# A change to a kernel

A Trainium2 kernel in raw Bass. Each change is traced through the code before it is run; then its result is given, and at the end why.

## The inputs

From the reference program:

~~~python
kernel_name = 'mk_conv_seq_d2_conv_nchw64_685f7f'
~~~

The reference program's inputs, by name, type and shape:

~~~text
x: float32 [32, 64, 56, 56]
L0_conv_W2: float32 [8, 8, 36]
L0_conv_b2: float32 [64]
L0_conv_W3: float32 [8, 8, 120]
L0_conv_b3: float32 [64]
L0_conv_beta2: float32 [1, 64, 1, 1]
L0_conv_beta3: float32 [1, 64, 1, 1]
L1_conv_w_inside: float32 [64, 64, 1, 1]
L1_conv_gamma1: float32 [64]
L1_conv_beta1: float32 [64]
L1_conv_mean1: float32 [64]
L1_conv_var1: float32 [64]
L1_conv_w_dw: float32 [64, 1, 3, 3]
L1_conv_gamma2: float32 [64]
L1_conv_beta2: float32 [64]
L1_conv_mean2: float32 [64]
L1_conv_var2: float32 [64]
~~~

## The kernel

This version passes the check below.

~~~python
from contextlib import ExitStack
import numpy as np
import concourse.bass as bass
import concourse.mybir as mybir
F32 = mybir.dt.float32
F32R = mybir.dt.float32r
ALU = mybir.AluOpType
ACT = mybir.ActivationFunctionType
AX = mybir.AxisListType
C, H, W = 64, 56, 56
HW = H * W
G, CPG = 8, 8
EPS = 1e-5
NCH = 7
LAG_T, LAG_U, LAG_R, LAG_Y = 2, 2, 4, 4
CH = HW // NCH
NT = 25
KEYS = [128] * 24 + [64]
MAIN = 3072
PIECE = MAIN // 2
BUDGET = 4400
BETWEEN = 500
REM = HW - MAIN
GROUPS = [range(a, b) for a, b in ((0, 4), (4, 8), (8, 12), (12, 16), (16, 19), (19, 22), (22, 25))]
BATCHES = [range(0, 7), range(7, 13), range(13, 19), range(19, 25)]
RING = 10
QC = 392
HALF = 1536
def group_of(t):
    return next(g for g, r in enumerate(GROUPS) if t in r)
def batch_of(t):
    return next(b for b, r in enumerate(BATCHES) if t in r)
class Fill:
    def __init__(self, kind, n, i, j, step):
        self.kind, self.n, self.i, self.j, self.step = kind, n, i, j, step
        if kind in "gr":
            self.ops = [(t, 0) for t in BATCHES[i]]
            self.cost = 115 if kind == "g" else 35
        elif kind == "o":
            self.ops = [(t, h) for t in GROUPS[i] for h in range(2)]
            self.cost = 348
        else:
            self.ops = [(t, q) for t in GROUPS[i] for q in range(4)]
            self.cost = 179
def plan(n_img, budget, between):
    pre = []
    for n in range(n_img):
        for b, r in enumerate(BATCHES):
            pre.append(Fill("r", n, b, 0, NT * n + r[0] - 3))
            pre.append(Fill("g", n, b, 0, -3 if n == 0 else NT * (n - 1) + 10 + 3 * b))
    pre.sort(key=lambda f: f.step)
    main = []
    for n in range(n_img):
        for g, r in enumerate(GROUPS):
            step = NT * n + r[-1] + 3
            main += [Fill("o", n, g, p, step) for p in range(4)]
            main += [Fill("z", n, g, i, step) for i in range(2)]
    steps, fills, ended = {}, [], {}
    s, cur, at = -3, None, 0
    while pre or main or cur:
        left, todo = budget, ([], [])
        while left > 0 or s < 0:
            if cur is None:
                if pre and pre[0].step <= s:
                    cur = pre.pop(0)
                elif main and main[0].step <= s:
                    cur = main.pop(0)
                else:
                    break
                fills.append(cur)
                at = 0
            part = int(left <= budget - between)
            todo[part].append((len(fills) - 1, at))
            left -= cur.cost
            at += 1
            if at == len(cur.ops):
                ended[len(fills) - 1] = s + 0.5 * part
                cur = None
        steps[s] = todo
        s += 1
    return steps, fills, ended, s
def build(nc, a, out, n_img):
    x = a["x"].rearrange("n c h w -> n c (h w)")
    yd = nc.dram_tensor("yd", (n_img, C, HW), F32, kind="Internal").ap()
    hld = nc.dram_tensor("hld", (n_img, 2, 32, HW), F32, kind="Internal").ap()
    layer0(nc, a, x, yd, hld, n_img)
    attention(nc, a, yd, hld, out.rearrange("n c h w -> n c (h w)"), n_img)
def layer0(nc, a, x, yd, hld, n_img):
    ctx = ExitStack()
    with ctx:
        def sb(name, shape, dt=F32):
            return ctx.enter_context(nc.sbuf_tensor("l0_" + name, shape, dt))
        def sem(name):
            return ctx.enter_context(nc.semaphore("l0_" + name))
        X2 = [sb(f"X2{i}", [128, HW]) for i in range(2)]
        X4 = [sb(f"X4{i}", [128, HW]) for i in range(2)]
        YO = [sb(f"YO{i}", [128, HW]) for i in range(2)]
        HO = sb("HO", [64, HW], F32R)
        LO = sb("LO", [64, HW], F32R)
        XX = [sb(f"XX{i}", [128, CH], F32R) for i in range(4)]
        XB = [sb(f"XB{i}", [128, CH]) for i in range(8)]
        P2 = [sb(f"P2{i}", [128, CH]) for i in range(4)]
        U = [sb(f"U{i}", [128, CH]) for i in range(4)]
        self_ = sb("self", [128, 8, 128])
        sel = sb("sel", [128, 8, 128], F32R)
        R = sb("R", [128, 32])
        alpha = sb("alpha", [128, 1])
        W3 = sb("W3", [128, 4, 128])
        W2 = sb("W2", [128, 4, 128])
        be3 = sb("be3", [128, 4, 128])
        be2 = sb("be2", [128, 4, 128])
        bias = sb("bias", [128, 4])
        bt = sb("bt", [128, 3])
        A = [ctx.enter_context(nc.psum_tensor(f"l0_A{i}", [128, 512], F32)) for i in range(3)]
        B = [ctx.enter_context(nc.psum_tensor(f"l0_B{i}", [128, 512], F32)) for i in range(2)]
        T = [ctx.enter_context(nc.psum_tensor(f"l0_T{i}", [128, 512], F32)) for i in range(2)]
        Y = ctx.enter_context(nc.psum_tensor("l0_Y", [128, 512], F32))
        s_c = sem("c")
        s_ld = [sem(f"ld{i}") for i in range(2)]
        s_st = [sem(f"st{i}") for i in range(2)]
        s_ms = sem("ms")
        v_w = sem("vw")
        v_wt = sem("vwt")
        p_ab = sem("pab")
        p_t = sem("pt")
        p_r = sem("pr")
        a_xb = sem("axb")
        a_h = sem("ah")
        a_hy = sem("ahy")
        g_l = sem("gl")
        g_ly = sem("gly")
        v_p2 = sem("vp2")
        v_u = sem("vu")
        v_y = sem("vy")
        NU = NCH * n_img
        NQ = 4 * NU
        def loaded(eng, n):
            eng.wait_ge(s_ld[n % 2], 96 * (n // 2 + 1))
        def stored(eng, n):
            eng.wait_ge(s_st[n % 2], 128 * (n // 2 + 1))
        def cols(u):
            return slice((u % NCH) * CH, (u % NCH + 1) * CH)
        block = ctx.enter_context(nc.Block())
        @block.sync
        def _(e):
            for dst, src in ((self_[:, :, :], a["sel"]), (W3[:, :, :], a["W3"]), (W2[:, :, :], a["W2"]),
                             (R[:, :], a["R"]), (alpha[:, :], a["alpha"]), (bias[:, :], a["bias"]),
                             (be3[:, :, :].rearrange("p m c -> p (m c)"), a["be3"].partition_broadcast(128)),
                             (be2[:, :, :].rearrange("p m c -> p (m c)"), a["be2"].partition_broadcast(128))):
                e.dma_start(dst, src).then_inc(s_c, 16)
            def load(n):
                b = n % 2
                if n >= 2:
                    e.wait_ge(g_l, NCH * (n - 1))
                    e.wait_ge(v_y, NCH * (n - 1))
                else:
                    e.wait_ge(s_ms, 2)
                for h in range(2):
                    e.dma_start(X2[b][64 * h:64 * h + 64, :], x[n]).then_inc(s_ld[b], 16)
                for m in range(4):
                    e.dma_start(X4[b][32 * m:32 * m + 16, :], x[n, 16 * m:16 * m + 16]).then_inc(s_ld[b], 16)
            load(0)
            if n_img > 1:
                load(1)
            for n in range(n_img):
                e.wait_ge(v_y, NCH * (n + 1))
                for m in range(4):
                    e.dma_start(yd[n, 16 * m:16 * m + 16], YO[n % 2][32 * m:32 * m + 16, :])\
                     .then_inc(s_st[n % 2], 16)
                if n + 2 < n_img:
                    load(n + 2)
                e.wait_ge(a_hy, NCH * (n + 1))
                e.wait_ge(g_ly, NCH * (n + 1))
                for part, t in enumerate((HO, LO)):
                    for m in range(2):
                        e.dma_start(hld[n, part, 16 * m:16 * m + 16], t[32 * m:32 * m + 16, :].bitcast(F32))\
                         .then_inc(s_st[n % 2], 16)
            for n in range(max(0, n_img - 2), n_img):
                stored(e, n)
        def low_y(e, u):
            n = u // NCH
            e.wait_ge(a_hy, u + 1)
            if u % NCH == 0 and n >= 1:
                stored(e, n - 1)
            e.tensor_tensor(LO[:, cols(u)], YO[n % 2][0:64, cols(u)], HO[:, cols(u)].bitcast(F32),
                            ALU.subtract).then_inc(g_ly, 1)
        @block.gpsimd
        def _(e):
            for i in range(2):
                e.memset(X4[i][:, :], 0.0).then_inc(s_ms, 1)
            def low_x(u):
                e.wait_ge(a_h, u + 1)
                e.tensor_tensor(XX[u % 4][64:128, :], X2[(u // NCH) % 2][64:128, cols(u)],
                                XX[u % 4][64:128, :].bitcast(F32), ALU.subtract).then_inc(g_l, 1)
            low_x(0)
            low_x(1)
            for u in range(NU):
                if u + 2 < NU:
                    low_x(u + 2)
                if u >= 1:
                    low_y(e, u - 1)
            low_y(e, NU - 1)
        @block.scalar
        def _(e):
            def high_x(u):
                if u % NCH == 0:
                    loaded(e, u // NCH)
                if u >= 4:
                    e.wait_ge(p_ab, 4 * (u - 3))
                e.activation(XX[u % 4][:, :], X2[(u // NCH) % 2][:, cols(u)], ACT.Copy).then_inc(a_h, 1)
            def high_y(u):
                n = u // NCH
                e.wait_ge(v_y, u + 1)
                if u % NCH == 0 and n >= 1:
                    stored(e, n - 1)
                e.activation(HO[:, cols(u)], YO[n % 2][0:64, cols(u)], ACT.Copy).then_inc(a_hy, 1)
            high_x(0)
            high_x(1)
            for q in range(NQ):
                u = q // 4
                e.wait_ge(p_ab, q + 1)
                if q >= 8:
                    e.wait_ge(v_u, q - 7)
                e.activation(XB[q % 8][:, :], B[q % 2][:, 0:CH], ACT.Copy).then_inc(a_xb, 1)
                if q % 4 == 1 and u + 2 < NU:
                    high_x(u + 2)
                if q % 4 == 3 and u >= 2:
                    high_y(u - 2)
            for u in range(max(0, NU - 2), NU):
                high_y(u)
        @block.vector
        def _(e):
            k = [0]
            def link(ins):
                ins.then_inc(v_w, 1)
                k[0] += 1
                e.wait_ge(v_w, k[0])
            e.wait_ge(s_c, 16 * 8)
            link(e.tensor_copy(sel[:, :, :], self_[:, :, :]))
            link(e.tensor_tensor(W3[:, :, :], W3[:, :, :], be3[:, :, :], ALU.mult))
            link(e.tensor_scalar(W3[:, :, :], W3[:, :, :], 0.1, None, ALU.mult))
            link(e.tensor_tensor(W2[:, :, :], W2[:, :, :], be2[:, :, :], ALU.mult))
            link(e.tensor_tensor(W3[:, :, :], W3[:, :, :], W2[:, :, :], ALU.add))
            link(e.tensor_tensor(bt[:, 0:1], bias[:, 2:3], bias[:, 3:4], ALU.mult))
            link(e.tensor_scalar(bt[:, 1:2], bt[:, 0:1], 0.1, None, ALU.mult))
            link(e.tensor_tensor(bt[:, 2:3], bias[:, 0:1], bias[:, 1:2], ALU.mult))
            link(e.tensor_tensor(bt[:, 0:1], bt[:, 1:2], bt[:, 2:3], ALU.add))
            e.tensor_copy(bt[:, 1:2], bt[:, 0:1]).then_inc(v_wt, 1)
            e.wait_ge(v_wt, 1)
            def pairs(q):
                e.wait_ge(a_xb, q + 1)
                if q >= 4:
                    e.wait_ge(p_t, q - 3)
                e.scalar_tensor_tensor(out=P2[q % 4][:, :], in0=A[q % 3][:, 0:CH], scalar=alpha[:, 0:1],
                                       in1=XB[q % 8][:, :], op0=ALU.add, op1=ALU.mult).then_inc(v_p2, 1)
            def outer(q):
                e.wait_ge(p_t, q + 1)
                if q >= 4:
                    e.wait_ge(p_r, q - 3)
                e.tensor_tensor(U[q % 4][:, :], T[q % 2][:, 0:CH], XB[q % 8][:, :], ALU.mult).then_inc(v_u, 1)
            def close(u):
                n = u // NCH
                e.wait_ge(p_r, 4 * u + 4)
                if u % NCH == 0:
                    loaded(e, n)
                    if n >= 2:
                        stored(e, n - 2)
                        e.wait_ge(a_hy, NCH * (n - 1))
                        e.wait_ge(g_ly, NCH * (n - 1))
                e.scalar_tensor_tensor(out=YO[n % 2][:, cols(u)], in0=Y[:, 0:CH], scalar=bt[:, 0:1],
                                       in1=X4[n % 2][:, cols(u)], op0=ALU.add, op1=ALU.add).then_inc(v_y, 1)
            for i in range(NQ + LAG_Y):
                if i < NQ:
                    pairs(i)
                if 0 <= i - LAG_U < NQ:
                    outer(i - LAG_U)
                u, m = divmod(i - LAG_Y, 4)
                if m == 3 and 0 <= u < NU:
                    close(u)
        @block.tensor
        def _(e):
            for i in range(NQ + LAG_R):
                if i < NQ:
                    q, u, m = i, i // 4, i % 4
                    if q == 0:
                        e.wait_ge(v_wt, 1)
                    if m == 0:
                        e.wait_ge(g_l, u + 1)
                    if q >= 3:
                        e.wait_ge(v_p2, q - 2)
                    e.matmul(A[q % 3][:, 0:CH], sel[:, m, :], XX[u % 4][:, :], start=True, stop=True)
                    if q >= 2:
                        e.wait_ge(a_xb, q - 1)
                    e.matmul(B[q % 2][:, 0:CH], sel[:, 4 + m, :], XX[u % 4][:, :], start=True, stop=True)\
                     .then_inc(p_ab, 1)
                q = i - LAG_T
                if 0 <= q < NQ:
                    e.wait_ge(v_p2, q + 1)
                    if q >= 2:
                        e.wait_ge(v_u, q - 1)
                    e.matmul(T[q % 2][:, 0:CH], W3[:, q % 4, :], P2[q % 4][:, :], start=True, stop=True)\
                     .then_inc(p_t, 1)
                q = i - LAG_R
                if 0 <= q < NQ:
                    u, m = q // 4, q % 4
                    e.wait_ge(v_u, q + 1)
                    if m == 0 and u >= 1:
                        e.wait_ge(v_y, u)
                    e.matmul(Y[32 * m:32 * m + 32, 0:CH], R[:, :], U[q % 4][:, :], start=True, stop=True)\
                     .then_inc(p_r, 1)
def attention(nc, a, yd, hld, out, n_img):
    steps, fills, ended, s_end = plan(n_img, BUDGET, BETWEEN)
    total = NT * n_img
    index = {(f.kind, f.n, f.i, f.j): k for k, f in enumerate(fills)}
    ends = {}
    for k, s in ended.items():
        ends.setdefault(s, []).append(k)
    for n in range(n_img):
        for b, r in enumerate(BATCHES):
            assert ended[index["r", n, b, 0]] < NT * n + r[0]
            assert ended[index["g", n, b, 0]] < NT * n + 1
    for s in range(RING, total):
        n, t = divmod(s - RING, NT)
        assert ended[index["z", n, group_of(t), 1]] <= s
    ctx = ExitStack()
    with ctx:
        def sb(name, shape, dt=F32):
            return ctx.enter_context(nc.sbuf_tensor("at_" + name, shape, dt))
        def sem(name):
            return ctx.enter_context(nc.semaphore("at_" + name))
        ring = sb("ring", [128, RING, HW])
        THM = [sb(f"THM{i}", [128, HW], F32R) for i in range(2)]
        THS = sb("THS", [128, HW], F32R)
        YT = [sb(f"YT{i}", [65, 896]) for i in range(2)]
        GT = [sb(f"GT{i}", [128, NT, C]) for i in range(2)]
        SREM = sb("SREM", [128, 2, 7, REM])
        ACC = sb("ACC", [128, 4, QC])
        ZACC = sb("ZACC", [128, 2, QC])
        OUTB = sb("OUTB", [128, HW // 2])
        CIN = sb("CIN", [128, 30, 58])
        ZB = sb("ZB", [128, 30, 56])
        TMP = sb("TMP", [128, HW // 2])
        ZC = sb("ZC", [98, 32])
        MX = sb("MX", [128, 2 * NT, 3])
        NM = sb("NM", [128, 4])
        ZS = sb("ZS", [128, 4, 3])
        ZT = sb("ZT", [128, 4])
        RZ = sb("RZ", [128, 4])
        ones = sb("ones", [128, 32])
        WG = sb("WG", [65, C])
        bn1 = sb("bn1", [65, 5, C])
        bn2 = sb("bn2", [128, 5])
        bq = sb("bq", [128, 5])
        w9 = sb("w9", [128, 9])
        PS = ctx.enter_context(nc.psum_tensor("at_S", [128, MAIN], F32))
        AV = [ctx.enter_context(nc.psum_tensor(f"at_AV{i}", [128, 512], F32)) for i in range(2)]
        att = nc.dram_tensor("att", (2, C, HW), F32, kind="Internal").ap()
        zd = nc.dram_tensor("zd", (2, HW), F32, kind="Internal").ap()
        rzd = nc.dram_tensor("rzd", (2, HW), F32, kind="Internal").ap()
        s_c = sem("c")
        s_thm = [sem(f"thm{i}") for i in range(2)]
        s_ths = [sem(f"ths{i}") for i in range(2)]
        s_yt = [sem(f"yt{i}") for i in range(2)]
        s_acc = sem("acc")
        s_zc = sem("zc")
        s_rz = sem("rz")
        s_ep = sem("ep")
        s_out = sem("out")
        g_ms = sem("gms")
        g_w = sem("gw")
        g_done = sem("gdone")
        a_sq = sem("asq")
        v_w = sem("vw")
        v_wt = sem("vwt")
        v_ms = sem("vms")
        v_nm = sem("vnm")
        v_r = sem("vr")
        v_ev = sem("vev")
        v_rc = sem("vrc")
        pe_s = sem("pes")
        pe_f = sem("pef")
        a_p1 = sem("ap1")
        a_p2 = sem("ap2")
        block = ctx.enter_context(nc.Block())
        def ready_at(n):
            return ended[index["z", n, len(GROUPS) - 1, 1]]
        @block.sync
        def _(e):
            for dst, src in ((bn1[:, 0:4, :].rearrange("p a c -> p (a c)"), a["bn1"].partition_broadcast(65)),
                             (bn1[0:64, 4, :], a["wg"]), (bn2[:, 0:4], a["bn2"]), (w9[:, :], a["w9"])):
                e.dma_start(dst, src).then_inc(s_c, 16)
            e.wait_ge(g_ms, 3)
            def thm(n):
                if n >= 2:
                    e.wait_ge(pe_s, 2 * NT * (n - 1))
                for blk in range(4):
                    e.dma_start(THM[n % 2][32 * blk:32 * blk + 32, :].bitcast(F32), hld[n, blk % 2]).then_inc(s_thm[n % 2], 16)
            def ths(n, h):
                lo, hi = (0, HALF) if h == 0 else (HALF, HW)
                if n >= 1:
                    e.wait_ge(pe_s, 2 * (NT * (n - 1) + (12 if h == 0 else NT)))
                for blk in range(4):
                    e.dma_start(THS[32 * blk:32 * blk + 32, lo:hi].bitcast(F32), hld[n, blk // 2, :, lo:hi])\
                     .then_inc(s_ths[h], 16)
            def yt(n, b):
                k = 4 * n + b
                if k >= 2:
                    e.wait_ge(pe_f, index["g", (k - 2) // 4, (k - 2) % 4, 0] + 1)
                r = BATCHES[b]
                lo, hi = 128 * r[0], min(128 * (r[-1] + 1), HW)
                e.dma_start(YT[k % 2][0:64, 0:hi - lo], yd[n, :, lo:hi]).then_inc(s_yt[k % 2], 16)
            def acc_out(n, kind, i):
                e.wait_ge(v_ev, index[kind, n, len(GROUPS) - 1, i] + 1)
                if kind == "o":
                    for h in range(2):
                        q = 2 * i + h
                        e.dma_start(att[n % 2, :, QC * q:QC * q + QC], ACC[64 * h:64 * h + 64, i, :])\
                         .then_inc(s_acc, 16)
                else:
                    for j in range(4):
                        q = 4 * i + j
                        e.dma_start(zd[n % 2, QC * q:QC * q + QC].rearrange("(o q) -> o q", o=1),
                                    ZACC[32 * j:32 * j + 1, i, :]).then_inc(s_acc, 16)
            def z_in(n):
                e.wait_ge(s_acc, 256 * (n + 1))
                e.dma_start(ZC[:, :], zd[n % 2].rearrange("(p f) -> p f", f=32)).then_inc(s_zc, 16)
            def z_out(n):
                e.wait_ge(v_rc, n + 1)
                e.dma_start(rzd[n % 2].rearrange("(p f) -> p f", f=32), ZC[:, :]).then_inc(s_rz, 16)
                e.wait_ge(s_rz, 16 * (n + 1))
                if n >= 1:
                    e.wait_ge(g_done, n)
                    e.wait_ge(s_out, 32 * n)
                for h in range(2):
                    p = slice(64 * h, 64 * h + 64)
                    r0, r1, d0 = (0, 29, 1) if h == 0 else (27, 56, 0)
                    e.dma_start(ZB[p, d0:d0 + 29, :].rearrange("p r w -> p (r w)"),
                                rzd[n % 2, W * r0:W * r1].partition_broadcast(64)).then_inc(s_ep, 16)
                    e.dma_start(CIN[p, d0:d0 + 29, 1:57],
                                att[n % 2, :, W * r0:W * r1].rearrange("c (r w) -> c r w", w=W)).then_inc(s_ep, 16)
                    e.dma_start(OUTB[p, :], yd[n, :, HW // 2 * h:HW // 2 * (h + 1)]).then_inc(s_ep, 16)
            def store(n):
                e.wait_ge(g_done, n + 1)
                for h in range(2):
                    e.dma_start(out[n, :, HW // 2 * h:HW // 2 * (h + 1)], OUTB[64 * h:64 * h + 64, :])\
                     .then_inc(s_out, 16)
            todo = []
            for n in range(n_img):
                f = NT * n
                todo.append((f - NT + 0.2 if n >= 1 else -9, thm, (n,)))
                todo.append((f - NT + 13 if n >= 1 else -8, ths, (n, 0)))
                todo.append((f + 0.1 if n >= 1 else -7, ths, (n, 1)))
                for b in range(4):
                    k = index["g", n, b, 0]
                    todo.append((ended[k] - 5 + 0.01 * b if n >= 1 else -6 + 0.1 * b, yt, (n, b)))
                for kind, m in (("o", 4), ("z", 2)):
                    for i in range(m):
                        todo.append((ended[index[kind, n, len(GROUPS) - 1, i]] + 1, acc_out, (n, kind, i)))
                r = ready_at(n)
                todo.append((r + 1.5, z_in, (n,)))
                todo.append((r + 4, z_out, (n,)))
                todo.append((r + 15, store, (n,)))
            for _, f, args in sorted(todo, key=lambda v: v[0]):
                f(*args)
            e.wait_ge(s_out, 32 * n_img)
        @block.gpsimd
        def _(e):
            for t in (ones,):
                e.memset(t[:, :], 1.0).then_inc(g_ms, 1)
            e.memset(CIN[:, :, :], 0.0).then_inc(g_ms, 1)
            e.memset(ZB[:, :, :], 0.0).then_inc(g_ms, 1)
            k = [0]
            def link(ins):
                ins.then_inc(g_w, 1)
                k[0] += 1
                e.wait_ge(g_w, k[0])
            O3 = OUTB[:, :].rearrange("p (r w) -> p r w", w=W)
            T3 = TMP[:, :].rearrange("p (r w) -> p r w", w=W)
            e.wait_ge(v_wt, 1)
            for n in range(n_img):
                e.wait_ge(s_ep, 96 * (n + 1))
                link(e.tensor_tensor(CIN[:, :, 1:57], CIN[:, :, 1:57], ZB[:, :, :], ALU.mult))
                link(e.tensor_scalar(OUTB[:, :], OUTB[:, :], 1.0, bq[:, 4:5], ALU.mult, ALU.add))
                for i in range(3):
                    for j in range(3):
                        v = 3 * i + j
                        link(e.tensor_scalar(T3, CIN[:, i:i + 28, j:j + 56], w9[:, v:v + 1], 0.0,
                                             ALU.mult, ALU.add))
                        if v < 8:
                            link(e.tensor_tensor(O3, O3, T3, ALU.add))
                        else:
                            e.tensor_tensor(O3, O3, T3, ALU.add).then_inc(g_done, 1)
        @block.scalar
        def _(e):
            e.wait_ge(v_w, 2)
            e.activation(bn1[:, 3, :], bn1[:, 3, :], ACT.Sqrt).then_inc(a_sq, 1)
            e.activation(bn2[:, 3:4], bn2[:, 3:4], ACT.Sqrt).then_inc(a_sq, 1)
            def first(s):
                n, t = divmod(s, NT)
                k, i = KEYS[t], s % 4
                e.wait_ge(v_nm, s + 1)
                if s >= RING:
                    m, u = divmod(s - RING, NT)
                    e.wait_ge(pe_f, index["z", m, group_of(u), 1] + 1)
                b = batch_of(t)
                dst = ring[0:k, s % RING, :]
                for c, (lo, hi, src) in enumerate(((0, PIECE, PS[0:k, 0:PIECE]), (PIECE, MAIN, PS[0:k, PIECE:MAIN]),
                                                   (MAIN, HW, SREM[0:k, b % 2, t - BATCHES[b][0], :]))):
                    e.activation(dst[:, lo:hi], src, ACT.Exp, bias=NM[0:k, i:i + 1],
                                 accum_out=ZS[0:k, i, c:c + 1]).then_inc(a_p1, 1)
            def second(s):
                k, i = KEYS[s % NT], s % 4
                e.wait_ge(v_r, s + 1)
                v = ring[0:k, s % RING, :]
                e.activation(v, v, ACT.Exp, scale=RZ[0:k, i:i + 1]).then_inc(a_p2, 1)
            for s in range(total + 1):
                if s < total:
                    first(s)
                if s >= 1:
                    second(s - 1)
        @block.vector
        def _(e):
            k = [0]
            def link(ins):
                ins.then_inc(v_w, 1)
                k[0] += 1
                e.wait_ge(v_w, k[0])
            for i in range(2):
                e.memset(YT[i][64:65, :], 1.0).then_inc(v_ms, 1)
            e.wait_ge(s_c, 16 * 4)
            link(e.tensor_scalar(bn1[:, 3, :], bn1[:, 3, :], EPS, None, ALU.add))
            link(e.tensor_scalar(bn2[:, 3:4], bn2[:, 3:4], EPS, None, ALU.add))
            e.wait_ge(a_sq, 2)
            link(e.reciprocal(bn1[:, 3, :], bn1[:, 3, :]))
            link(e.tensor_tensor(bn1[:, 0, :], bn1[:, 0, :], bn1[:, 3, :], ALU.mult))
            link(e.tensor_tensor(bn1[:, 2, :], bn1[:, 2, :], bn1[:, 0, :], ALU.mult))
            link(e.tensor_tensor(WG[0:64, :], bn1[0:64, 4, :], bn1[0:64, 0, :], ALU.mult))
            link(e.tensor_tensor(WG[64:65, :], bn1[64:65, 1, :], bn1[64:65, 2, :], ALU.subtract))
            link(e.reciprocal(bq[:, 0:1], bn2[:, 3:4]))
            link(e.tensor_tensor(bq[:, 1:2], bn2[:, 0:1], bq[:, 0:1], ALU.mult))
            link(e.tensor_tensor(bq[:, 2:3], bn2[:, 2:3], bq[:, 1:2], ALU.mult))
            link(e.tensor_tensor(bq[:, 4:5], bn2[:, 1:2], bq[:, 2:3], ALU.subtract))
            e.tensor_scalar(w9[:, :], w9[:, :], bq[:, 1:2], float(W) / float(H), ALU.mult, ALU.mult)\
             .then_inc(v_wt, 1)
            def piecemax(s, c):
                n, t = divmod(s, NT)
                r, i = KEYS[t], s % (2 * NT)
                e.wait_ge(pe_s, 2 * s + c + 1)
                return e.tensor_reduce(MX[0:r, i, c:c + 1], PS[0:r, PIECE * c:PIECE * (c + 1)], axis=AX.X,
                                       op=ALU.max)
            def negmax(s):
                n, t = divmod(s, NT)
                r, i = KEYS[t], s % (2 * NT)
                link(piecemax(s, 1))
                if s >= 4:
                    e.wait_ge(a_p1, 3 * (s - 3))
                e.tensor_reduce(NM[0:r, s % 4:s % 4 + 1], MX[0:r, i, :], axis=AX.X, op=ALU.max, negate=True)\
                 .then_inc(v_nm, 1)
            def recip(s):
                r, i = KEYS[s % NT], s % 4
                e.wait_ge(a_p1, 3 * (s + 1))
                if s >= 4:
                    e.wait_ge(a_p2, s - 3)
                link(e.tensor_reduce(ZT[0:r, i:i + 1], ZS[0:r, i, :], axis=AX.X, op=ALU.add))
                e.reciprocal(RZ[0:r, i:i + 1], ZT[0:r, i:i + 1]).then_inc(v_r, 1)
            def evacuate(f):
                fl, src = fills[f], AV[f % 2]
                e.wait_ge(pe_f, f + 1)
                if fl.kind in "gr":
                    r = BATCHES[fl.i]
                    full = [t for t in r if KEYS[t] == 128]
                    spans = [(128, full[0], len(full))] + [(KEYS[t], t, 1) for t in r if KEYS[t] != 128]
                    for p, t0, m in spans:
                        o = t0 - r[0]
                        v = src[0:p, 64 * o:64 * (o + m)].rearrange("p (t c) -> p t c", c=64)
                        if fl.kind == "g":
                            ins = e.tensor_scalar(GT[fl.n % 2][0:p, t0:t0 + m, :], v, 0.0, 6.0, ALU.max, ALU.min)
                        else:
                            prev = 4 * fl.n + fl.i - 2
                            if prev >= 0:
                                pn, pb = divmod(prev, 4)
                                e.wait_ge(a_p1, 3 * (NT * pn + BATCHES[pb][-1] + 1))
                            e.tensor_copy(SREM[0:p, fl.i % 2, o:o + m, :], v)
                            i0 = NT * (fl.n % 2) + t0
                            ins = e.tensor_reduce(MX[0:p, i0:i0 + m, 2:3], v, axis=AX.X, op=ALU.max)
                elif fl.kind == "o":
                    v = ACC[:, fl.j, :]
                    if fl.i == 0:
                        if fl.n >= 1:
                            e.wait_ge(s_acc, 256 * fl.n)
                        ins = e.tensor_copy(v, src[:, 0:QC])
                    else:
                        ins = e.tensor_tensor(v, src[:, 0:QC], v, ALU.add)
                else:
                    v = ZACC[:, fl.j, :]
                    if fl.i == 0:
                        if fl.n >= 1:
                            e.wait_ge(s_acc, 256 * fl.n)
                        ins = e.tensor_copy(v, src[:, 0:QC])
                    else:
                        ins = e.tensor_tensor(v, src[:, 0:QC], v, ALU.add)
                ins.then_inc(v_ev, 1)
            rc = {int(ready_at(n)) + 4: n for n in range(n_img)}
            for s in range(-3, s_end + 5):
                if 0 <= s < total:
                    piecemax(s, 0)
                for f in ends.get(s, []):
                    evacuate(f)
                if 0 <= s < total:
                    negmax(s)
                if 1 <= s <= total:
                    recip(s - 1)
                for f in ends.get(s + 0.5, []):
                    evacuate(f)
                if s in rc:
                    n = rc[s]
                    e.wait_ge(s_zc, 16 * (n + 1))
                    e.reciprocal(ZC[:, :], ZC[:, :]).then_inc(v_rc, 1)
        @block.tensor
        def _(e):
            def scores(s, c):
                n, t = divmod(s, NT)
                r = KEYS[t]
                if t == 0 and c == 0:
                    e.wait_ge(s_thm[n % 2], 64 * (n // 2 + 1))
                    e.wait_ge(s_ths[0], 64 * (n + 1))
                if t == 12 and c == 0:
                    e.wait_ge(s_ths[1], 64 * (n + 1))
                lhs = THS[:, 128 * t:128 * t + r]
                if s >= 1:
                    e.wait_ge(a_p1, 3 * (s - 1) + c + 1)
                for q in range(PIECE * c, PIECE * (c + 1), 512):
                    ins = e.matmul(PS[0:r, q:q + 512], lhs, THM[n % 2][:, q:q + 512], start=True, stop=True)
                ins.then_inc(pe_s, 1)
            def op(f, i):
                fl = fills[f]
                dst = AV[f % 2]
                t, j = fl.ops[i]
                r = KEYS[t]
                if i == 0:
                    if f >= 2:
                        e.wait_ge(v_ev, f - 1)
                    if fl.kind == "g":
                        if fl.n == 0 and fl.i == 0:
                            e.wait_ge(v_wt, 1)
                        k = 4 * fl.n + fl.i
                        e.wait_ge(s_yt[k % 2], 16 * (k // 2 + 1))
                    elif fl.kind == "r":
                        e.wait_ge(s_thm[fl.n % 2], 64 * (fl.n // 2 + 1))
                        e.wait_ge(s_ths[0], 64 * (fl.n + 1))
                        if fl.i >= 1:
                            e.wait_ge(s_ths[1], 64 * (fl.n + 1))
                    else:
                        e.wait_ge(a_p2, NT * fl.n + GROUPS[fl.i][-1] + 1)
                        e.wait_ge(v_ev, index["g", fl.n, 3, 0] + 1)
                o = t - BATCHES[fl.i][0] if fl.kind in "gr" else 0
                slot = (NT * fl.n + t) % RING
                if fl.kind == "g":
                    ins = e.matmul(dst[0:r, 64 * o:64 * o + 64], YT[(4 * fl.n + fl.i) % 2][:, 128 * o:128 * o + r],
                                   WG[:, :], start=True, stop=True)
                elif fl.kind == "r":
                    ins = e.matmul(dst[0:r, 64 * o:64 * o + 64], THS[:, 128 * t:128 * t + r],
                                   THM[fl.n % 2][:, MAIN:HW], start=True, stop=True)
                elif fl.kind == "o":
                    q = QC * (2 * fl.j + j)
                    ins = e.matmul(dst[64 * j:64 * j + 64, 0:QC], GT[fl.n % 2][0:r, t, :], ring[0:r, slot, q:q + QC],
                                   start=(t == GROUPS[fl.i][0]), stop=(t == GROUPS[fl.i][-1]))
                else:
                    q = QC * (4 * fl.j + j)
                    ins = e.matmul(dst[32 * j:32 * j + 32, 0:QC], ones[0:r, :], ring[0:r, slot, q:q + QC],
                                   start=(t == GROUPS[fl.i][0]), stop=(t == GROUPS[fl.i][-1]))
                if i == len(fl.ops) - 1:
                    ins.then_inc(pe_f, 1)
            e.wait_ge(g_ms, 3)
            e.wait_ge(v_ms, 2)
            for s in range(-3, s_end):
                for c in range(2):
                    if 0 <= s < total:
                        scores(s, c)
                    for f, i in steps[s][c]:
                        op(f, i)
def tables():
    sel = np.zeros((128, 8, 128), np.float32)
    alpha = np.zeros((128, 1), np.float32)
    red = np.zeros((128, 32), np.float32)
    linear = {7: (0, 7), 0: (6, 0), **{b: (7, b) for b in range(1, 7)}}
    pair = {(a_, b): ((7, 0) if (a_, b) == (0, 7) else (a_, b)) for a_ in range(8) for b in range(a_, 8)}
    for gg in range(2):
        for row in linear.values():
            alpha[64 * gg + 8 * row[0] + row[1]] = 1.0
        for o in range(8):
            red[64 * gg + 8 * o:64 * gg + 8 * o + 8, 8 * gg + o] = 1.0
    for m in range(4):
        for gg in range(2):
            c0 = 16 * m + 8 * gg
            for ra, rb in pair.values():
                col = 64 * gg + 8 * ra + rb
                for part in range(2):
                    sel[64 * part + c0 + ra, m, col] = 1.0
            for ra in range(8):
                for rb in range(8):
                    for part in range(2):
                        sel[64 * part + c0 + rb, 4 + m, 64 * gg + 8 * ra + rb] = 1.0
    return sel, alpha, red, linear, pair
def lay_out(inputs):
    f = np.float32
    sel, alpha, red, linear, pair = tables()
    W2, W3 = np.asarray(inputs["L0_conv_W2"]), np.asarray(inputs["L0_conv_W3"])
    t3 = [(i, j, k) for i in range(8) for j in range(i, 8) for k in range(j, 8)]
    t2 = [(i, j) for i in range(8) for j in range(i, 8)]
    w3, w2 = np.zeros((128, 4, 128), f), np.zeros((128, 4, 128), f)
    for g in range(8):
        m, gg = divmod(g, 2)
        for o in range(8):
            for c, (i, j, k) in enumerate(t3):
                ra, rb = pair[j, k]
                w3[64 * gg + 8 * ra + rb, m, 64 * gg + 8 * o + i] = W3[g, o, c]
            for c, (i, j) in enumerate(t2):
                ra, rb = linear[j]
                w2[64 * gg + 8 * ra + rb, m, 64 * gg + 8 * o + i] = W2[g, o, c]
    def gapped(v):
        return np.concatenate([np.asarray(v).reshape(4, 16), np.zeros((4, 16), f)], 1).reshape(128)
    beta2, beta3 = (np.asarray(inputs[k]).reshape(C) for k in ("L0_conv_beta2", "L0_conv_beta3"))
    bias = np.stack([gapped(inputs["L0_conv_b2"]), gapped(beta2), gapped(inputs["L0_conv_b3"]), gapped(beta3)], 1)
    vec = {k: np.asarray(inputs["L1_conv_" + k]) for k in
           ("gamma1", "beta1", "mean1", "var1", "gamma2", "beta2", "mean2", "var2")}
    bn2 = np.stack([np.tile(vec[k], 2) for k in ("gamma2", "beta2", "mean2", "var2")], 1)
    w9 = np.asarray(inputs["L1_conv_w_dw"]).reshape(C, 9)
    return {
        "x": np.asarray(inputs["x"]),
        "sel": sel, "alpha": alpha, "R": red, "W3": w3, "W2": w2,
        "be3": np.repeat(beta3, 8), "be2": np.repeat(beta2, 8), "bias": bias,
        "bn1": np.concatenate([vec[k] for k in ("gamma1", "beta1", "mean1", "var1")]),
        "wg": np.asarray(inputs["L1_conv_w_inside"]).reshape(C, C).T,
        "bn2": bn2, "w9": np.concatenate([w9, w9], 0),
    }
def program(nc, arrays):
    a = {}
    for name, v in arrays.items():
        a[name] = nc.dram_tensor(f"in_{name}", v.shape, mybir.dt.from_np(v.dtype), kind="ExternalInput").ap()
    n_img = arrays["x"].shape[0]
    out = nc.dram_tensor("out_0", (n_img, C, H, W), F32, kind="ExternalOutput").ap()
    build(nc, a, out, n_img)
def kernel(**inputs):
    import concourse.bacc as bacc
    from concourse.bass_utils import run_bass_kernel_spmd
    arrays = {k: np.ascontiguousarray(v) for k, v in lay_out(inputs).items()}
    nc = bacc.Bacc("TRN2", target_bir_lowering=False, num_devices=1, dynamic_dma_scratch_size=1024)
    program(nc, arrays)
    r = run_bass_kernel_spmd(nc, [{f"in_{k}": v for k, v in arrays.items()}], core_ids=[0])
    return r.results[0]["out_0"]
~~~

## The check

Each version is built for the chip and then run in the instruction-level simulator with its race detector on. The run must end, and the outputs must be finite and agree with the reference within bounds. A version can fail by a data race, a semaphore race, a deadlock, NaN or inf, wrong values, a read of memory that it has not written, or a refusal by the build. The simulator fills memory that was never written with NaN and refuses most reads of bytes that still belong to an earlier tile.

## Change 1, to the kernel above

~~~diff
--- before.py
+++ after.py
@@ -18,8 +18,7 @@
 KEYS = [128] * 24 + [64]
 MAIN = 3072
 PIECE = MAIN // 2
-BUDGET = 4400
-BETWEEN = 500
+LAT = 90
 REM = HW - MAIN
 GROUPS = [range(a, b) for a, b in ((0, 4), (4, 8), (8, 12), (12, 16), (16, 19), (19, 22), (22, 25))]
 BATCHES = [range(0, 7), range(7, 13), range(13, 19), range(19, 25)]
@@ -31,54 +30,146 @@
 def batch_of(t):
     return next(b for b, r in enumerate(BATCHES) if t in r)
 class Fill:
-    def __init__(self, kind, n, i, j, step):
-        self.kind, self.n, self.i, self.j, self.step = kind, n, i, j, step
-        if kind in "gr":
-            self.ops = [(t, 0) for t in BATCHES[i]]
-            self.cost = 115 if kind == "g" else 35
-        elif kind == "o":
-            self.ops = [(t, h) for t in GROUPS[i] for h in range(2)]
-            self.cost = 348
-        else:
-            self.ops = [(t, q) for t in GROUPS[i] for q in range(4)]
-            self.cost = 179
-def plan(n_img, budget, between):
-    pre = []
+    def __init__(self, kind, n, i, j, first, last):
+        self.kind, self.n, self.i, self.j, self.first, self.last = kind, n, i, j, first, last
+        tiles = BATCHES[i] if kind in "gr" else GROUPS[i]
+        width = {"g": 1, "r": 1, "o": 2, "z": 4}[kind]
+        self.units = [[(t, h) for h in range(width)] for t in tiles]
+        self.cost = {"g": 115, "r": 110, "o": 700, "z": 720}[kind]
+        self.clear = {"g": 560, "r": 1100, "o": 520, "z": 520}[kind]
+def plan(n_img):
+    total = NT * n_img
+    pre, main = [], []
     for n in range(n_img):
         for b, r in enumerate(BATCHES):
-            pre.append(Fill("r", n, b, 0, NT * n + r[0] - 3))
-            pre.append(Fill("g", n, b, 0, -3 if n == 0 else NT * (n - 1) + 10 + 3 * b))
-    pre.sort(key=lambda f: f.step)
-    main = []
-    for n in range(n_img):
+            f = NT * n + r[0]
+            pre.append(Fill("r", n, b, 0, f - 4 if f else -1, f - 2 if f else -1))
+            f = NT * (n - 1) + 8 + 4 * b
+            pre.append(Fill("g", n, b, 0, f if n else -1, f + 3 if n else -1))
         for g, r in enumerate(GROUPS):
-            step = NT * n + r[-1] + 3
-            main += [Fill("o", n, g, p, step) for p in range(4)]
-            main += [Fill("z", n, g, i, step) for i in range(2)]
-    steps, fills, ended = {}, [], {}
-    s, cur, at = -3, None, 0
-    while pre or main or cur:
-        left, todo = budget, ([], [])
-        while left > 0 or s < 0:
-            if cur is None:
-                if pre and pre[0].step <= s:
-                    cur = pre.pop(0)
-                elif main and main[0].step <= s:
-                    cur = main.pop(0)
-                else:
-                    break
-                fills.append(cur)
-                at = 0
-            part = int(left <= budget - between)
-            todo[part].append((len(fills) - 1, at))
-            left -= cur.cost
-            at += 1
-            if at == len(cur.ops):
-                ended[len(fills) - 1] = s + 0.5 * part
-                cur = None
-        steps[s] = todo
-        s += 1
-    return steps, fills, ended, s
+            first = NT * n + r[-1]
+            main += [Fill("o", n, g, p, first, 0) for p in range(4)]
+            main += [Fill("z", n, g, i, first, 0) for i in range(2)]
+    pre.sort(key=lambda f: (f.last, f.kind == "g"))
+    inf = float("inf")
+    fills, ended, cleared = [], {}, {}
+    pe, dve = [], []
+    end_s, end_a, end_p2, end_m, end_r = {}, {}, {}, {}, {}
+    group_end = {}
+    tp = ta = td = 0.0
+    n_s = n_a = n_m = n_r = n_ev = 0
+    cur, at, t_fill = None, 0, {}
+    while pre or main or cur or n_r < total or n_ev < len(fills):
+        cand = []
+        if n_s < 2 * total:
+            s, h = divmod(n_s, 2)
+            cand.append((max(tp, 0 if s == 0 else end_a.get((s - 1, h), inf) + LAT), 0, "S"))
+        s_now = (n_s + 1) // 2
+        if cur is not None:
+            f = fills[cur]
+            cand.append((max(tp, t_fill[cur]), 1, "op"))
+        else:
+            k = len(fills)
+            free = -inf if k < 2 else cleared.get(k - 2, inf) + LAT
+            pick = None
+            if pre and pre[0].last < s_now:
+                pick = pre
+            elif main and max(end_p2.get(main[0].first, inf) + LAT, free) <= tp:
+                pick = main
+            elif pre and pre[0].first < s_now:
+                pick = pre
+            elif main:
+                pick = main
+            if pick:
+                f = pick[0]
+                t = max(tp, free, 0 if f.kind in "gr" else end_p2.get(f.first, inf) + LAT)
+                cand.append((t, 1, "new"))
+        best_p = min(cand) if cand else (inf, 9, "")
+        if n_a < total * 2 + 1:
+            s, part = divmod(n_a, 2)
+            if part == 0 and s < total:
+                free = 0.0
+                if s >= RING:
+                    m, u = divmod(s - RING, NT)
+                    free = group_end.get((m, group_of(u)), inf) + LAT
+                t_a = max(ta, end_m.get(s, inf) + LAT, free)
+            elif part == 0:
+                t_a = ta
+            else:
+                t_a = ta if s == 0 else max(ta, end_r.get(s - 1, inf) + LAT)
+        else:
+            t_a = inf
+        cv = []
+        if n_m < 3 * total:
+            s, part = divmod(n_m, 3)
+            if part < 2:
+                cv.append((max(td, end_s.get((s, part), inf) + LAT), 1, "M"))
+            else:
+                cv.append((max(td, end_m[s, 1] + 120), 0, "nm"))
+        if n_r < total:
+            cv.append((max(td, end_a.get((n_r, 2), inf) + LAT), 2, "r"))
+        if n_ev < len(fills) and n_ev in ended:
+            t = max(td, t_fill[n_ev] + LAT)
+            s, part = divmod(n_m, 3)
+            work = {0: 3700, 1: 2000, 2: 200}[part]
+            slack = part != 2 and max(t, td) + fills[n_ev].clear + work < ta
+            cv.append((t, 0.5 if slack else 3, "ev"))
+        best_v = min(cv) if cv else (inf, 9, "")
+        if min(best_p[0], t_a, best_v[0]) == inf:
+            raise ValueError("the plan is stuck")
+        if t_a <= best_p[0] and t_a <= best_v[0]:
+            s, part = divmod(n_a, 2)
+            if part == 0 and s < total:
+                end_a[s, 0] = t_a + 1420
+                end_a[s, 1] = t_a + 1510 + 1420
+                end_a[s, 2] = ta = t_a + 3020 + 330
+            elif part == 1 and s >= 1:
+                end_p2[s - 1] = ta = t_a + 2800
+            n_a += 1
+            if n_a == 2 * total:
+                n_a += 1
+                end_p2[total - 1] = ta = max(ta, end_r.get(total - 1, ta)) + 2800
+        elif best_p[0] <= best_v[0]:
+            t, _, what = best_p
+            if what == "S":
+                s, h = divmod(n_s, 2)
+                tp = end_s[s, h] = t + 660
+                pe.append(("S", s, h))
+                n_s += 1
+            else:
+                if what == "new":
+                    fills.append(pick.pop(0))
+                    cur, at = len(fills) - 1, 0
+                f = fills[cur]
+                pe.append(("op", cur, at))
+                t_fill[cur] = tp = t + f.cost
+                at += 1
+                if at == len(f.units):
+                    ended[cur] = (n_s - 1) // 2
+                    if f.kind == "z" and f.j == 1:
+                        group_end[f.n, f.i] = tp
+                    cur = None
+        else:
+            t, _, what = best_v
+            if what == "M":
+                s, part = divmod(n_m, 3)
+                td = end_m[s, part] = t + 1670
+                dve.append(("M", s, part))
+                n_m += 1
+            elif what == "nm":
+                s = n_m // 3
+                td = end_m[s] = t + 70
+                dve.append(("nm", s))
+                n_m += 1
+            elif what == "r":
+                td = end_r[n_r] = t + 160
+                dve.append(("r", n_r))
+                n_r += 1
+            else:
+                td = cleared[n_ev] = t + fills[n_ev].clear
+                dve.append(("ev", n_ev))
+                n_ev += 1
+    return pe, dve, fills, ended
 def build(nc, a, out, n_img):
     x = a["x"].rearrange("n c h w -> n c (h w)")
     yd = nc.dram_tensor("yd", (n_img, C, HW), F32, kind="Internal").ap()
@@ -309,19 +400,9 @@
                     e.matmul(Y[32 * m:32 * m + 32, 0:CH], R[:, :], U[q % 4][:, :], start=True, stop=True)\
                      .then_inc(p_r, 1)
 def attention(nc, a, yd, hld, out, n_img):
-    steps, fills, ended, s_end = plan(n_img, BUDGET, BETWEEN)
+    pe_order, dve_order, fills, ended = plan(n_img)
     total = NT * n_img
     index = {(f.kind, f.n, f.i, f.j): k for k, f in enumerate(fills)}
-    ends = {}
-    for k, s in ended.items():
-        ends.setdefault(s, []).append(k)
-    for n in range(n_img):
-        for b, r in enumerate(BATCHES):
-            assert ended[index["r", n, b, 0]] < NT * n + r[0]
-            assert ended[index["g", n, b, 0]] < NT * n + 1
-    for s in range(RING, total):
-        n, t = divmod(s - RING, NT)
-        assert ended[index["z", n, group_of(t), 1]] <= s
     ctx = ExitStack()
     with ctx:
         def sb(name, shape, dt=F32):
@@ -374,6 +455,7 @@
         v_wt = sem("vwt")
         v_ms = sem("vms")
         v_nm = sem("vnm")
+        v_m = sem("vm")
         v_r = sem("vr")
         v_ev = sem("vev")
         v_rc = sem("vrc")
@@ -546,12 +628,12 @@
                 n, t = divmod(s, NT)
                 r, i = KEYS[t], s % (2 * NT)
                 e.wait_ge(pe_s, 2 * s + c + 1)
-                return e.tensor_reduce(MX[0:r, i, c:c + 1], PS[0:r, PIECE * c:PIECE * (c + 1)], axis=AX.X,
-                                       op=ALU.max)
+                e.tensor_reduce(MX[0:r, i, c:c + 1], PS[0:r, PIECE * c:PIECE * (c + 1)], axis=AX.X,
+                                op=ALU.max).then_inc(v_m, 1)
             def negmax(s):
                 n, t = divmod(s, NT)
                 r, i = KEYS[t], s % (2 * NT)
-                link(piecemax(s, 1))
+                e.wait_ge(v_m, 2 * s + 2)
                 if s >= 4:
                     e.wait_ge(a_p1, 3 * (s - 3))
                 e.tensor_reduce(NM[0:r, s % 4:s % 4 + 1], MX[0:r, i, :], axis=AX.X, op=ALU.max, negate=True)\
@@ -563,6 +645,9 @@
                     e.wait_ge(a_p2, s - 3)
                 link(e.tensor_reduce(ZT[0:r, i:i + 1], ZS[0:r, i, :], axis=AX.X, op=ALU.add))
                 e.reciprocal(RZ[0:r, i:i + 1], ZT[0:r, i:i + 1]).then_inc(v_r, 1)
+            def shares(n):
+                e.wait_ge(s_zc, 16 * (n + 1))
+                e.reciprocal(ZC[:, :], ZC[:, :]).then_inc(v_rc, 1)
             def evacuate(f):
                 fl, src = fills[f], AV[f % 2]
                 e.wait_ge(pe_f, f + 1)
@@ -600,22 +685,13 @@
                     else:
                         ins = e.tensor_tensor(v, src[:, 0:QC], v, ALU.add)
                 ins.then_inc(v_ev, 1)
-            rc = {int(ready_at(n)) + 4: n for n in range(n_img)}
-            for s in range(-3, s_end + 5):
-                if 0 <= s < total:
-                    piecemax(s, 0)
-                for f in ends.get(s, []):
-                    evacuate(f)
-                if 0 <= s < total:
-                    negmax(s)
-                if 1 <= s <= total:
-                    recip(s - 1)
-                for f in ends.get(s + 0.5, []):
-                    evacuate(f)
-                if s in rc:
-                    n = rc[s]
-                    e.wait_ge(s_zc, 16 * (n + 1))
-                    e.reciprocal(ZC[:, :], ZC[:, :]).then_inc(v_rc, 1)
+            acts = {"M": piecemax, "nm": negmax, "r": recip, "ev": evacuate}
+            for n in range(n_img):
+                late = dve_order.index(("ev", index["z", n, len(GROUPS) - 1, 1])) + 14
+                dve_order.insert(late, ("rc", n))
+            acts["rc"] = shares
+            for what, *args in dve_order:
+                acts[what](*args)
         @block.tensor
         def _(e):
             def scores(s, c):
@@ -632,10 +708,10 @@
                 for q in range(PIECE * c, PIECE * (c + 1), 512):
                     ins = e.matmul(PS[0:r, q:q + 512], lhs, THM[n % 2][:, q:q + 512], start=True, stop=True)
                 ins.then_inc(pe_s, 1)
-            def op(f, i):
+            def unit(f, i):
                 fl = fills[f]
                 dst = AV[f % 2]
-                t, j = fl.ops[i]
+                t = fl.units[i][0][0]
                 r = KEYS[t]
                 if i == 0:
                     if f >= 2:
@@ -655,30 +731,30 @@
                         e.wait_ge(v_ev, index["g", fl.n, 3, 0] + 1)
                 o = t - BATCHES[fl.i][0] if fl.kind in "gr" else 0
                 slot = (NT * fl.n + t) % RING
-                if fl.kind == "g":
-                    ins = e.matmul(dst[0:r, 64 * o:64 * o + 64], YT[(4 * fl.n + fl.i) % 2][:, 128 * o:128 * o + r],
-                                   WG[:, :], start=True, stop=True)
-                elif fl.kind == "r":
-                    ins = e.matmul(dst[0:r, 64 * o:64 * o + 64], THS[:, 128 * t:128 * t + r],
-                                   THM[fl.n % 2][:, MAIN:HW], start=True, stop=True)
-                elif fl.kind == "o":
-                    q = QC * (2 * fl.j + j)
-                    ins = e.matmul(dst[64 * j:64 * j + 64, 0:QC], GT[fl.n % 2][0:r, t, :], ring[0:r, slot, q:q + QC],
-                                   start=(t == GROUPS[fl.i][0]), stop=(t == GROUPS[fl.i][-1]))
-                else:
-                    q = QC * (4 * fl.j + j)
-                    ins = e.matmul(dst[32 * j:32 * j + 32, 0:QC], ones[0:r, :], ring[0:r, slot, q:q + QC],
-                                   start=(t == GROUPS[fl.i][0]), stop=(t == GROUPS[fl.i][-1]))
-                if i == len(fl.ops) - 1:
+                for _, j in fl.units[i]:
+                    if fl.kind == "g":
+                        ins = e.matmul(dst[0:r, 64 * o:64 * o + 64], YT[(4 * fl.n + fl.i) % 2][:, 128 * o:128 * o + r],
+                                       WG[:, :], start=True, stop=True)
+                    elif fl.kind == "r":
+                        ins = e.matmul(dst[0:r, 64 * o:64 * o + 64], THS[:, 128 * t:128 * t + r],
+                                       THM[fl.n % 2][:, MAIN:HW], start=True, stop=True)
+                    elif fl.kind == "o":
+                        q = QC * (2 * fl.j + j)
+                        ins = e.matmul(dst[64 * j:64 * j + 64, 0:QC], GT[fl.n % 2][0:r, t, :], ring[0:r, slot, q:q + QC],
+                                       start=(t == GROUPS[fl.i][0]), stop=(t == GROUPS[fl.i][-1]))
+                    else:
+                        q = QC * (4 * fl.j + j)
+                        ins = e.matmul(dst[32 * j:32 * j + 32, 0:QC], ones[0:r, :], ring[0:r, slot, q:q + QC],
+                                       start=(t == GROUPS[fl.i][0]), stop=(t == GROUPS[fl.i][-1]))
+                if i == len(fl.units) - 1:
                     ins.then_inc(pe_f, 1)
             e.wait_ge(g_ms, 3)
             e.wait_ge(v_ms, 2)
-            for s in range(-3, s_end):
-                for c in range(2):
-                    if 0 <= s < total:
-                        scores(s, c)
-                    for f, i in steps[s][c]:
-                        op(f, i)
+            for what, f, i in pe_order:
+                if what == "S":
+                    scores(f, i)
+                else:
+                    unit(f, i)
 def tables():
     sel = np.zeros((128, 8, 128), np.float32)
     alpha = np.zeros((128, 1), np.float32)
~~~

### Trace

1. The hunks in diff order.
 - Constants: `BUDGET` and `BETWEEN` go, `LAT = 90` comes.
 - `Fill`: has `first`/`last`, `units` (one key tile per unit), and costs in ns.
 - `plan`: now simulates PE, ACT and DVE times and returns `pe_order`, `dve_order`, `fills`, `ended`.
 - `attention` head: the step loops over `ended` and their asserts go.
 - New semaphore `v_m`.
 - `piecemax`: increments `v_m`. `negmax`: waits `v_m >= 2*s+2` in place of `link(piecemax(s, 1))`. It touches MX and NM.
 - `shares(n)`: the reciprocal over ZC, moved into a function.
 - DVE loop: walks `dve_order`, with "rc" inserted 14 places after the last z evacuation.
 - PE: `op` becomes `unit`, which issues all matmuls of one tile; its loop walks `pe_order`.

2. `unit` against `op`. An "o" unit issues h = 0, 1 for one tile and a "z" unit issues four quarters, the same sequence that the old flat `ops` list held. The start and stop flags depend on `t` only, and each accumulation group has its own partitions (64-row halves or 32-row quarters). `pe_f` increments once, on the last matmul of the last unit. The waits under `if i == 0` are unchanged, and AV[f % 2] reuse is held by `e.wait_ge(v_ev, f - 1)`. That needs evacuations in fill order, which `n_ev` rising by one supplies. Nothing is lost here.

3. `v_m` counting. Does any M run out of order? `divmod(n_m, 3)` emits M(s,0), M(s,1), nm(s) in that order, so `v_m` after M(s,1) is 2s+2, equal to the wait. For s = 0 the value is 2, and for s = 49 it is 100. DVE is the only incrementer. The columns MX[:, i, 0:2] are therefore complete when negmax starts.

4. negmax reads `MX[0:r, i, :]`, three columns. Column 2 comes from `evacuate` of an "r" fill: `e.tensor_reduce(MX[0:p, i0:i0 + m, 2:3], v, ...)`, which increments only `v_ev`. DVE never waits on `v_ev`. Formerly two things covered this read: the assert `ended["r"] < NT*n + r[0]` put the evacuation in an earlier step or before the link, and `link(piecemax(s, 1))` was issued after the evacuation and waited for. Both are gone, so everything depends on where `plan` places "ev" relative to M(s,1) and nm(s).

5. Running the planner from zero. The sorted `pre` starts r(0,0), g(0,0), g(0,1), and so on, with last = -1.
 - PE: S(0,0) ties at time 0 with the fill and wins by priority 0; tp = 660. DVE could take M(0,0) at 750, but S(0,1) at 660 comes first; tp = 1320.
 - S(1,0) needs end_a[0,0], which is infinite. M(0,0) goes at 750; td = 2420.
 - PE then takes r(0,0): seven units at 110, from 1320 to 2090. `ended[0]` is set. g(0,0) begins at 2090.

6. DVE at td = 2420. M(0,1) is (2420, 1). ev of fill 0 is max(2420, 2090+90) = 2420. Its slack test is 2420 + 1100 + 2000 < ta with ta = 0.0, which is false, so its priority is 3. The tuple minimum is M(0,1), and end_m[0,1] = 4090.

7. DVE at td = 4090. nm(0) is `max(td, end_m[s, 1] + 120)` = 4210 with priority 0. ev of fill 0 is (4090, 3). Tuples compare time first, so 4090 wins over 4210 despite the priorities. PE has g(0,0) finished at 2895, and its next fill needs `cleared.get(0)`, still infinite; S(1,0) is infinite as well; ACT needs `end_m[0]`, also infinite. So ev of fill 0 is chosen and td becomes 5190. Next, nm(0) and ev of g(0,0) are both at 5190, and nm wins with priority 0.
 The order therefore begins M(0,0), M(0,1), ev r(0,0), nm(0).

8. What DVE issues for those last two: wait `pe_f >= 1`; `tensor_copy` into SREM; `tensor_reduce` writing MX[0:128, 0:7, 2:3] with `v_ev` += 1; then `e.wait_ge(v_m, 2)`, already met by M(0,1), which precedes the evacuation; no `a_p1` wait since s = 0 < 4; then the `tensor_reduce` reading MX[0:128, 0, :]. The write and the read of MX[:, 0, 2] are adjacent with no wait that covers the write.

9. Does the engine's own order close it? The Trainium skill's VectorE page says that the DRAIN does not make a same-engine read after write safe, and records a `[P,1]` `tensor_reduce` result read stale by the next op when no semaphore stands between. The kernel itself puts `link` between all its other adjacent dependent DVE operations. Nothing orders this pair.

10. SREM in the same evacuation: ACT reads it after `v_nm >= 1`, raised by a later DVE instruction on the strict FIFO, so this path differs from the unwaited read. Later batches (r(0,1), last = 5, tile 7) are placed steps ahead, with recip links in between, so they look less exposed.

11. Other places. WAR on NM is kept by `a_p1 >= 3*(s-3)`, and on PS by `a_p1 >= 3*(s-1)+c+1`. `shares` keeps its `s_zc` wait; an insert index past the list end simply appends. Whether the later PE, DVE and sync orders could wait on one another cannot be fully unrolled by hand; the planner makes each PE and DVE action follow its modelled producers, so no cycle stands out. SBUF and operand forms are unchanged.

12. Weighing. The adjacency in step 8 is fixed at build time, so it exists on every schedule, and it occurs at the first tile of attention. A data race on MX column 2 between the r(0,0) evacuation and negmax(0) is the expected first failure. A deadlock later in the orders is only a possibility.

Verdict before the run: it fails with a data race (chance of passing: 9 in 100).

### Result

The version failed with a data race.

~~~text
RaceCondition: Single-core race (core 0)
READ(at_MX) without proper synchronization with prior op WRITE(at_MX) which is DVE instruction #2044, but this READ is only synchronized with DVE instructions through #2042.
Prior Instruction I-28589 : DVE TensorReduce out=[dt.float32@at_MX_set+2:[[150, 128], [3, 7]]] in=[dt.float32@at_AV0_set:[[512, 128], [64, 7], [1, 64]]] op=AluOpType.max axis=AxisListType.X  update:S[at_vev]++1
Current Instruction I-28591 : DVE TensorReduce wait:S[at_vm]>=2 out=[dt.float32@at_NM_set:[[4, 128], [1, 1]]] in=[dt.float32@at_MX_set:[[150, 128], [1, 3]]] op=AluOpType.max axis=AxisListType.X negate=True  update:S[at_vnm]++1
~~~

## Trying a fix

Steps 4 to 9 found it: DVE instruction #2044, I-28589, is the r(0,0) reduce into at_MX+2. I-28591, negmax(0), waits only at_vm>=2, covering #2042. The repair tried here waits on that fill's v_ev and makes the planner keep that evacuation ahead of nm.

~~~diff
--- before.py
+++ after.py
@@ -106,5 +106,7 @@
                 cv.append((max(td, end_s.get((s, part), inf) + LAT), 1, "M"))
             else:
-                cv.append((max(td, end_m[s, 1] + 120), 0, "nm"))
+                n, t = divmod(s, NT)
+                rest = next((x for x, f in enumerate(fills) if (f.kind, f.n, f.i) == ("r", n, batch_of(t))), -1)
+                cv.append((max(td, end_m[s, 1] + 120, cleared.get(rest, inf)), 0, "nm"))
         if n_r < total:
             cv.append((max(td, end_a.get((n_r, 2), inf) + LAT), 2, "r"))
@@ -635,4 +637,5 @@
                 r, i = KEYS[t], s % (2 * NT)
                 e.wait_ge(v_m, 2 * s + 2)
+                e.wait_ge(v_ev, index["r", n, batch_of(t), 0] + 1)
                 if s >= 4:
                     e.wait_ge(a_p1, 3 * (s - 3))
~~~

The v_ev wait covers the reduce that writes column 2, for every batch. The planner now offers nm only after that evacuation is placed, so DVE should not wait for its own later instruction. For tile 0 the modelled time stays 5190. The remaining risk is a second fault hidden by the first: a wait cycle between the sync queue and the new orders, or a reuse of GT or ACC that the old steps kept apart. Those orders look consistent. Chance of passing: 77 in 100.

The patched version passed the check.

The run confirms that the simulator reports no race or deadlock with the two hunks together; the patched version was not run on a chip. The patch cures the fault: the read waits for its producer. In return `negmax` waits for the end of that evacuation, and the planner may place `nm` later in the order; the plan by units is kept. The wait hunk was never tested without the planner hunk, so the planner hunk's need is not proven.

## Why change 1 failed

A read on VectorE needs a wait that covers every writer of its bytes; an earlier writer on the same queue is included, and needs a wait or an explicit drain. Before the change, `link(piecemax(s, 1))` raised `v_w` after the evacuation had been issued and waited for it, and the assert on `ended[index["r", n, b, 0]]` kept that order.

A chip may be exposed too: the Trainium skill's VectorE page reports stale reads with no semaphore between two consecutive operations, both of a per-partition scalar operand and of a tensor input, the tail of a tile that the previous operation wrote. Here the result is read as a tensor input, and this pair was not run on a chip.

The trace in hindsight. The forecast was right. Step 7 decided it by placing "ev r(0,0)" straight before nm(0); steps 8 and 9 showed that no wait covers the write of column 2. Step 9 is false in "between all its other adjacent dependent DVE operations": after the change the second `piecemax` and `negmax` of a key tile are such a pair, and they are ordered by the `v_m` wait and not by `link`; the point that a wait stands between such pairs holds. Step 11's doubt about deadlock is settled only for the patched version, which passed.

To carry over. When a change reorders work on VectorE or swaps a wait that covered every earlier instruction for a counter of one producer, list every writer of the bytes read next and check that a wait, or for a writer on the same queue a wait or an explicit drain, covers each.
